# A change to a kernel

A Trainium2 kernel in Tile for eight cores. Each change is traced through the code before it is run; then its result is given, and at the end why.

## The inputs

From the reference program:

~~~python
kernel_name = 'mk_conv_preact_d2_conv_nchw192_c01b93'
~~~

The reference program's inputs, by name, type and shape, before any split over the cores:

~~~text
x: bfloat16 [32, 192, 64, 64]
L0_conv_w_qk: bfloat16 [384, 192, 1, 1]
L0_conv_b_qk: bfloat16 [384]
L0_conv_w_q5: bfloat16 [192, 1, 5, 5]
L0_conv_b_q5: bfloat16 [192]
L0_conv_w_k5: bfloat16 [192, 1, 5, 5]
L0_conv_b_k5: bfloat16 [192]
L0_conv_w_v: bfloat16 [192, 192, 1, 1]
L0_conv_b_v: bfloat16 [192]
L0_conv_w_cape: bfloat16 [192, 1, 5, 5]
L0_conv_b_cape: bfloat16 [192]
L1_conv_z: bfloat16 [1, 32, 55, 55]
L1_conv_W1: bfloat16 [64, 32]
L1_conv_b1: bfloat16 [64]
L1_conv_f1: bfloat16 [1, 64, 1, 1]
L1_conv_W2: bfloat16 [64, 64]
L1_conv_b2: bfloat16 [64]
L1_conv_f2: bfloat16 [1, 64, 1, 1]
L1_conv_W3: bfloat16 [192, 64]
L1_conv_deltas: bfloat16 [1, 192, 1, 1]
L1_conv_shift: bfloat16 [1, 192, 1, 1]
L1_conv_bias: bfloat16 [1, 192, 1, 1]
L1_conv_distance_map: bfloat16 [1, 1, 55, 55]
~~~

## The kernel

This version passes the check below. Parts that the changes do not touch are left out, as marked.

~~~python
from contextlib import ExitStack
import numpy as np
import ml_dtypes
import concourse.bass as bass
import concourse.tile as tile
from concourse import mybir
from concourse.libnrt import PhysicalAddress, get_dma_mask_from_physical, logical_to_physical_core_id
BF = mybir.dt.bfloat16
F32 = mybir.dt.float32
I32 = mybir.dt.int32
AF = mybir.ActivationFunctionType
ALU = mybir.AluOpType
AX = mybir.AxisListType
PE, ACT, POOL, DVE, SP = (mybir.EngineType.PE, mybir.EngineType.Activation, mybir.EngineType.Pool,
                          mybir.EngineType.DVE, mybir.EngineType.SP)
NI = 16
NC_ = 48
CH = 4
NP = CH * 32
NCK = NI // CH
UNIT_TIME = CH * 16 * 0.48 + 36 * 0.8
PAIRS = (4, 4, 4, 4, 4, 2, 1, 1)
E5 = 6 * 66
EK = 58 * 91
F5, FK = 64, 64
SCALE = 48 ** -0.5
MAGIC = 12582912.0
Z_LO, Z_HI = 1e-30, 1e25
def input_shard_spec():
    hd = ("core_a", "core_b")
    return {
        "x": ("hbm", None, None, None),
        "L0_conv_w_q5": (hd, None, None, None),
# ... lines 34 to 44 left out
    }
def _col(ap, n):
    return ap.flatten().rearrange("(p f) -> p f", p=n)
def _full(h):
    return h[tuple(slice(None) for _ in h.shape)]
def kernel(tc, ins, outs):
    nc = tc.nc
    I = {k: _full(v) for k, v in ins.items()}
# ... lines 53 to 70 left out
    r5_d = nc.dram_tensor("r5_d", [F5 + NC_ * 3 * E5 + 512], BF)
    rk_d = nc.dram_tensor("rk_d", [FK + NC_ * EK + 512], BF)
    x1_d = nc.dram_tensor("x1_d", [128, 8, NI, 192], BF)
    stage = [nc.dram_tensor(f"stage{g}", [2 * m, 8, 16, 4096], BF) for g, m in enumerate(PAIRS)]
    pid = nc.sync.partition_id()
    hd = pid // 2
    with tc.sbuf_pool(name="const", bufs=1) as cp:
        ident = cp.tile([128, 128], BF, name="ident")
        ones = cp.tile([128, 128], F32, name="ones")
        nc.vector.memset(ones[:], 1.0)
        qkb = cp.tile([128, 2], F32, name="qkb")
        nc.vector.memset(qkb[:], 0.0)
        st2 = cp.tile([128, NI * 8, 6], F32, name="st2")
        rsx = cp.tile([128, NI, 4], F32, name="rsx")
        nmx = cp.tile([128, NI, 4], F32, name="nmx")
        wt = cp.tile([97, NI, 2, 193], BF, name="wt")
        with ExitStack() as es, ExitStack() as ets, ExitStack() as eps:
            def pool(name, bufs=1, psum=False, stack=es):
                f = tc.psum_pool if psum else tc.sbuf_pool
                return stack.enter_context(f(name=name, bufs=bufs, reuse_waits="tile"))
            ems = ExitStack()
            ems.enter_context(tc.manual_schedule(engines={SP}))
            x1p, zp = pool("x1c"), pool("z")
            Zf = [zp.tile([128, NP * 193], BF, name=f"Z{k}") for k in range(2)]
            Z = [z[:].rearrange("p (n c) -> p n c", c=193) for z in Zf]
            pp1 = pool("gn1_ps", psum=True, stack=eps)
            pp2 = pool("setup_ps", psum=True, stack=eps)
            with tc.sbuf_pool(name="gn1", bufs=1) as gp:
                gn1(tc, nc, I, x, wt, ident, ident_d, gm_d, im_d, sel_d, hm_d, pid, hd, carve(Zf[0], 0, 128, [24576], BF),
                    gp, pp1, qkb, r5_d)
                filter_table(tc, nc, I, ident, Zf[1], gp, pp2, rk_d)
            eps.close()
            ap = pool("ap", 2)
            bp, xp = pool("bp", 2, stack=ets), pool("xp", stack=ets)
            atp = pool("at_ps", 1, True, eps)
            ebs = ExitStack()
            spp, abp = pool("sps_ps", 1, True, ebs), pool("ab_ps", 4, True, ebs)
            xts = [xp.tile([97, 2, 4096], BF, name=f"xt{k}") for k in range(2)]
            for t in xts:
                nc.vector.memset(t[96:97, 0, :], 1.0)
            t5s = {}
            def load_x(img):
                if img < NI:
                    nc.sync.dma_start(out=xts[img % 2][0:96, :, :], in_=x[img].rearrange("(k c) h w -> c k (h w)", k=2))
            def load_t5(k):
                if k < NCK * 12:
                    t5s[k] = bp.tile([128, 12 * E5], BF, name="t5", bufs=3)
                    n = 11 * E5 + 5 * 66 + 64
                    src = bass.AP(tensor=r5_d, offset=F5 + (k % 12) * 12 * E5 + 2, ap=[[66, 2], [-1, 64], [1, n]])
                    nc.sync.dma_start(out=t5s[k][:, 0:n], in_=src)
            ems.close()
            ems.enter_context(tc.manual_schedule(engines={SP, PE}))
            for k in range(2):
                load_x(k)
            for k in range(3):
                load_t5(k)
            def units(ck):
                return convs(tc, nc, ck, Z[ck % 2], wt, xts, load_x, load_t5, t5s, bp, abp)
            for _ in units(0):
                pass
            g = carve(Zf[0], 0, 128, [4, 2, NI, 192], BF)
            for ck in range(NCK):
                last = ck == NCK - 1
                if last:
                    ets.close()
                    ebs.close()
                    spp = pool("sps2_ps", 3, True, eps)
                    tkp = pool("tk", 3)
                    L = Long(nc, rk_d, tkp)
                    for k in range(NCK - 1):
                        load_g(nc, g, x1_d, None, k)
                    for k in range(3):
                        L.load(k)
                side = norm_g(nc, g, rsx, nmx, range(12), (nc.vector,)) if last else None
                x1 = attend(tc, nc, ck, Z[ck % 2], None if last else units(ck + 1), 1 if last else 0, ident, ones, qkb,
                            st2, rsx, nmx, x1_d, x1p, ap, atp, spp, side)
            ems.close()
            load_g(nc, g, None, x1, NCK - 1)
            for _ in norm_g(nc, g, rsx, nmx, range(12, 16), (nc.vector, nc.scalar)):
                pass
            x1 = carve(Zf[1], 0, 128, [8, NI, 192], BF)
            for jb in range(4):
                for r in range(2):
                    nc.sync.dma_start(out=x1[:, 4 * r + jb, :, :], in_=x1_d[:, 4 * r + jb, :, :])
            yp = pool("yp", 2)
            eps.close()
            L.run(tc, g, x1, ident, stage, out, yp, pool("l_ps", 2, True), pool("lt_ps", 4, True))
def carve(Z, off, parts, shape, dt):
    n = int(np.prod(shape)) * (2 if dt == F32 else 1)
    v = Z[0:parts, off:off + n]
    if dt == F32:
        v = v.bitcast(F32)
    names = ["a", "b", "c", "d"][:len(shape)]
    if len(shape) > 1:
        v = v.rearrange(f"p ({' '.join(names)}) -> p {' '.join(names)}", **dict(zip(names, shape)))
    return v
def load_g(nc, g, x1_d, x1l, ck):
    i4 = slice(ck * CH, ck * CH + CH)
    for r in range(2):
        for b in range(2):
            p = slice(64 * b, 64 * b + 64)
            if x1l is None:
                src = x1_d[p, 4 * r:4 * r + 4, i4, :]
            else:
                src = x1l[p, 4 * r:4 * r + 4].rearrange("p g i a c -> p g i (a c)")
            nc.sync.dma_start(out=g[64 * r:64 * r + 64, :, b, i4, :], in_=src)
def norm_g(nc, g, rsx, nmx, imgs, engs):
    k = 0
    for jb in range(4):
        for i in imgs:
            v = g[:, jb, :, i, :]
            eng = engs[k % len(engs)]
            k += 1
            if eng is nc.scalar:
                eng.activation(v, v, AF.Identity, bias=nmx[:, i, jb:jb + 1], scale=rsx[:, i, jb:jb + 1])
            else:
                eng.tensor_scalar(v, v, rsx[:, i, jb:jb + 1], nmx[:, i, jb:jb + 1], ALU.mult, ALU.add)
            yield
def gn1(tc, nc, I, x, wt, ident, ident_d, gm_d, im_d, sel_d, hm_d, pid, hd, own, gp, pp, qkb, r5_d):
    q = 6144
    for j in range(4):
        src = x[:, bass.ds(hd * 48, 48), :, :].rearrange("i (g c) h w -> i g (c h w)", g=8)
        nc.sync.dma_start(out=own[:, j * q:(j + 1) * q], in_=src[:, :, j * q:(j + 1) * q])
    nc.gpsimd.dma_start(out=ident[:], in_=ident_d[:, :])
    wr = gp.tile([96, 192], BF, name="wr")
    wqk = I["L0_conv_w_qk"].rearrange("o c a b -> o (c a b)")
    nc.sync.dma_start(out=wr[0:48, :], in_=wqk[bass.ds(hd * 48, 48), :])
    nc.sync.dma_start(out=wr[48:96, :], in_=wqk[bass.ds(hd * 48 + 192, 48), :])
    vr = gp.tile([48, 192], BF, name="vr")
    nc.gpsimd.dma_start(out=vr[:], in_=I["L0_conv_w_v"].rearrange("o c a b -> o (c a b)"))
    brow = gp.tile([1, 193], BF, name="brow")
    nc.vector.memset(brow[:], 1.0)
    bq = I["L0_conv_b_qk"].rearrange("(o c) -> o c", o=1)
    nc.sync.dma_start(out=brow[:, 0:48], in_=bq[:, bass.ds(hd * 48, 48)])
    nc.sync.dma_start(out=brow[:, 48:96], in_=bq[:, bass.ds(hd * 48 + 192, 48)])
    nc.gpsimd.dma_start(out=brow[:, 96:144], in_=I["L0_conv_b_v"].rearrange("(o c) -> o c", o=1))
    nc.gpsimd.dma_start(out=brow[:, 145:193], in_=I["L0_conv_b_cape"].rearrange("(o c) -> o c", o=1))
    gmt = gp.tile([128, 48], F32, name="gmt")
    nc.gpsimd.dma_start(out=gmt[:], in_=gm_d[:, :])
    imt = gp.tile([128, 16], F32, name="imt")
    nc.gpsimd.dma_start(out=imt[:], in_=im_d[:, :])
    hmt = gp.tile([128, 2], F32, name="hmt")
    nc.sync.dma_start(out=hmt[:], in_=hm_d[bass.ds(pid, 1), :].to_broadcast([128, 2]))
    selt = gp.tile([96, 2, 49], BF, name="selt")
    nc.sync.dma_start(out=selt[:], in_=sel_d[bass.ds(pid, 1), :, :].rearrange("o (k c) m -> (o c) k m", k=2))
    oneb = gp.tile([1, 16], BF, name="oneb")
    nc.vector.memset(oneb[:], 1.0)
    wT1 = gp.tile([96, 2, 144], BF, name="wT1")
    wps = pp.tile([96, 2, 144], BF, name="wps")
    for k in range(2):
        nc.tensor.transpose(wps[:, k, 0:96], wr[:, 96 * k:96 * k + 96], ident[0:96, 0:96])
        nc.tensor.transpose(wps[:, k, 96:144], vr[:, 96 * k:96 * k + 96], ident[0:48, 0:48])
    nc.vector.tensor_copy(wT1[:], wps[:])
    st = gp.tile([128, 36, 6], F32, name="st")
    mv = gp.tile([128, 2], F32, name="mv")
    mine = gp.tile([128, 2], F32, name="mine")
    every = gp.tile([128, 8, 2], F32, name="every")
    s2 = gp.tile([128, 2], F32, name="s2")
    nc.scalar.activation(own[:, 0:q], own[:, 0:q], AF.Identity, accum_out=s2[:, 0:1])
    nc.scalar.activation(own[:, 0:q], own[:, 0:q], AF.Square, accum_out=s2[:, 1:2])
    for j in range(36):
# ... lines 232 to 242 left out
    with tc.collective(replica_groups=[list(range(8))], shared_outs=[every[:]], sems=1) as cc:
        (recv,) = cc.sems
        inc = cc.remote_dma_broadcast_einops(every[:], mine[:], remote_sem=recv, repeat="R p f -> S p R f")
        cc.wait_inc(recv, inc, acquire=[every[:]])
    ev = every[:].rearrange("p (h b) f -> p h b f", b=2)
    half = gp.tile([128, 4, 2], F32, name="half")
    nc.vector.tensor_scalar(half[:], ev[:, :, 0, :], hmt[:, 0:1], None, ALU.mult)
    nc.vector.scalar_tensor_tensor(half[:], ev[:, :, 1, :], hmt[:, 1:2], half[:], ALU.mult, ALU.add)
    sps = pp.tile([96, 2, 2, 16], F32, name="sps")
    rs1 = gp.tile([96, 2, 16], F32, name="rs1")
    nm1 = gp.tile([96, 2, 16], BF, name="nm1")
    for f in range(2):
        spread = gp.tile([128, 4, 48], F32, name=f"spread{f}")
# ... lines 256 to 262 left out
    bps = pp.tile([16, 193], F32, name="bps")
# ... lines 264 to 266 left out
    bsb = gp.tile([16, 193], BF, name="bsb")
# ... lines 268 to 274 left out
    taps = gp.tile([48, 3, 25], BF, name="taps")
    for j, k in enumerate(("L0_conv_w_cape", "L0_conv_w_q5", "L0_conv_w_k5")):
        nc.gpsimd.dma_start(out=taps[:, j, :], in_=I[k].rearrange("c o h w -> c (o h w)"))
    b5 = gp.tile([128, 3], BF, name="b5")
# ... lines 279 to 283 left out
    r5 = gp.tile([48, 3, 6, 66], BF, name="r5")
# ... lines 285 to 288 left out
    zz = gp.tile([1, 512], BF, name="zz")
# ... lines 290 to 293 left out
def filter_table(tc, nc, I, ident, Z, sp, pp, rk_d):
    zt = carve(Z, 0, 32, [3025], BF)
    nc.scalar.dma_start(out=zt[:], in_=I["L1_conv_z"].rearrange("o c h w -> (o c) (h w)"))
    w1r = sp.tile([64, 32], BF, name="w1r")
    nc.scalar.dma_start(out=w1r[:], in_=I["L1_conv_W1"])
    w2r = sp.tile([64, 64], BF, name="w2r")
    nc.scalar.dma_start(out=w2r[:], in_=I["L1_conv_W2"])
    w3r = sp.tile([48, 64], BF, name="w3r")
    nc.scalar.dma_start(out=w3r[:], in_=I["L1_conv_W3"])
    pv = sp.tile([128, 4], BF, name="pv")
# ... lines 304 to 306 left out
    cv = sp.tile([48, 3], BF, name="cv")
# ... lines 308 to 311 left out
    zz = sp.tile([1, 512], BF, name="zz2")
    nc.vector.memset(zz[:], 0.0)
    fb = sp.tile([128, 4], F32, name="fb")
    inv = 1.0 / (2 * np.pi)
    for l in range(2):
        nc.vector.tensor_scalar(fb[:, 2 * l:2 * l + 1], pv[:, 2 * l + 1:2 * l + 2], inv, None, ALU.mult)
        nc.vector.tensor_tensor(fb[:, 2 * l + 1:2 * l + 2], fb[:, 2 * l:2 * l + 1], pv[:, 2 * l:2 * l + 1], ALU.mult)
    wT = sp.tile([128, 64 + 64 + 48], BF, name="wT")
    tps = pp.tile([128, 512], BF, name="tps")
    nc.tensor.transpose(tps[0:32, 0:64], w1r[:], ident[0:64, 0:64])
    for o in (0, 64):
        nc.tensor.transpose(tps[o:o + 64, 64:128], w2r[:], ident[0:64, 0:64])
        nc.tensor.transpose(tps[o:o + 64, 128:176], w3r[:], ident[0:48, 0:48])
    nc.vector.tensor_copy(wT[0:32, 0:64], tps[0:32, 0:64])
    nc.vector.tensor_copy(wT[:, 64:176], tps[:, 64:176])
    dec = sp.tile([48, 3], F32, name="dec")
    nc.vector.scalar_tensor_tensor(dec[:, 0:1], cv[:, 0:1], -1.0, cv[:, 0:1], ALU.mult, ALU.min)
    nc.vector.tensor_copy(dec[:, 1:3], cv[:, 1:3])
    rk = carve(Z, 6080, 48, [58, 91], BF)
    nc.gpsimd.memset(rk[:], 0.0)
    zv = zt[:].rearrange("c (h w) -> c w h", w=55)
    dv = dist[:].rearrange("c h w -> c w h")
    def wave(src_ps, l):
        a = sp.tile([128, 385], F32, name="a", bufs=2)
        nc.scalar.activation(a[:], src_ps, AF.Identity, bias=fb[:, 2 * l + 1:2 * l + 2], scale=fb[:, 2 * l:2 * l + 1])
        n = sp.tile([128, 385], F32, name="n", bufs=2)
        nc.gpsimd.tensor_scalar(n[:], a[:], MAGIC, MAGIC, ALU.add, ALU.subtract)
        r = sp.tile([128, 385], F32, name="r", bufs=2)
        nc.gpsimd.tensor_tensor(r[:], a[:], n[:], ALU.subtract)
        h = sp.tile([128, 385], BF, name=f"h{l}", bufs=2)
        nc.scalar.activation(h[:], r[:], AF.Sin, scale=6.283185)
        return h
    de = carve(Z, 11376, 48, [55, 55], F32)
    nc.scalar.activation(de[:], dv, AF.Exp, scale=dec[:, 0:1])
    for j in range(4):
        k0 = [7 * j, 27 + 7 * j]
        hp = pp.tile([128, 385], F32, name="hp")
        for s in range(2):
            nc.tensor.matmul(hp[64 * s:64 * s + 64, :], wT[0:32, 0:64], zv[:, k0[s]:k0[s] + 7, :], start=True, stop=True)
        h1 = wave(hp[:], 0)
        hp2 = pp.tile([128, 385], F32, name="hp2")
        for s in range(2):
            o = 64 * s
            nc.tensor.matmul(hp2[o:o + 64, :], wT[o:o + 64, 64:128], h1[o:o + 64, :], start=True, stop=True)
        h2 = wave(hp2[:], 1)
        for s in range(2):
            o = 64 * s
            kp = pp.tile([48, 385], F32, name="kp")
            nc.tensor.matmul(kp[:], wT[o:o + 64, 128:176], h2[o:o + 64, :], start=True, stop=True)
            nc.vector.scalar_tensor_tensor(rk[:, 2 + k0[s]:9 + k0[s], 0:55], de[:, k0[s]:k0[s] + 7, :], dec[:, 1:2],
                                           kp[:].rearrange("c (w h) -> c w h", w=7), ALU.add, ALU.mult)
    nc.vector.tensor_tensor(rk[:, 29, 27:28], rk[:, 29, 27:28], dec[:, 2:3], ALU.add)
    nc.scalar.dma_start(out=rk_d[0:FK].unsqueeze(0), in_=zz[0:1, 0:FK])
    nc.scalar.dma_start(out=rk_d[FK + NC_ * EK:FK + NC_ * EK + 512].unsqueeze(0), in_=zz[0:1, :])
    nc.scalar.dma_start(out=rk_d[FK:FK + NC_ * EK].rearrange("(c f) -> c f", c=48), in_=rk[:].rearrange("c s u -> c (s u)"))
def convs(tc, nc, ck, Z, wt, xts, load_x, load_t5, t5s, bp, abp):
    Zc = Z[:].rearrange("p (i a) c -> p c i a", a=32)
    for i in range(CH):
        img = ck * CH + i
        xt = xts[img % 2]
        xv = xt[:].rearrange("c k (h w) -> c k w h", w=64)
        for a2 in range(16):
            ps = abp.tile([128, 2, 193], F32, name="ab")
            for t in range(2):
                for b in range(2):
                    for k in range(2):
                        kk = 97 if k == 0 else 96
                        nc.tensor.matmul(ps[64 * b:64 * b + 64, t, :],
                                         xv[0:kk, k, 2 * (a2 * 2 + t) + 1 - b, :], wt[0:kk, img, k, :],
                                         start=(k == 0), stop=(k == 1))
            pos = i * 32 + a2 * 2
            if a2 % 2 == 0:
                nc.vector.tensor_copy(Z[:, pos:pos + 2, :], ps[:])
            else:
                nc.scalar.copy(Z[:, pos:pos + 2, :], ps[:])
            if a2 == 15:
                load_x(img + 2)
            yield 0.48
    for c4 in range(NC_ // 4):
        t5 = t5s[ck * 12 + c4]
        c0 = c4 * 4
        cape = bp.tile([128, NP, 4], BF, name="cape")
        cv_ = cape[:].rearrange("p n c -> p c n")
        for cv, zc in ((0, 96), (1, 0), (2, 48)):
            ps = abp.tile([128, 4, CH, 32], F32, name="ab")
            for ci in range(4):
                e = ci * 3 + cv
                for d in (0, 1, -1):
                    lo, hi = max(d, 0), 32 + min(d, 0)
                    for b in range(2):
                        s = 2 * (d + 1) + 1 - b
                        nc.tensor.matmul(ps[64 * b:64 * b + 64, ci, :, lo:hi],
                                         t5[:, e * E5 + s * 66:e * E5 + s * 66 + 64],
                                         Zc[:, zc + c0 + ci, :, lo - d:hi - d],
                                         start=(d == 0), stop=(d == -1))
            pf = ps[:].rearrange("p c i a -> p c (i a)")
# ... lines 408 to 417 left out
def attend(tc, nc, ck, Z, units, look, ident, ones, qkb, st2, rsx, nmx, x1_d, x1p, ap, atp, spp, side):
    x1 = x1p.tile([128, 8, CH, 32, 6], BF, name="x1")
    x1g = x1[:].rearrange("p g i a c -> p i a g c")
    rec_all = ap.tile([128, NP], F32, name="rec_all")
    qk, Ps, avs = {}, {}, {}
    def transposes(k):
        pos = k * 8
        tp = atp.tile([128, 2, 2, 256], BF, name="tp")
# ... lines 426 to 431 left out
        qT = ap.tile([128, 2, 256], BF, name="qT")
        kT = ap.tile([128, 2, 256], BF, name="kT")
# ... lines 434 to 436 left out
    def scores(h):
        wp = h % 2
        qT, kT = qk[h // 2]
        sps = spp.tile([128, 2, 512], F32, name="sps")
        for kt in range(2):
            for r in range(2):
                r0 = 64 * r
                nc.tensor.matmul(sps[:, r, kt * 256:kt * 256 + 256],
                                 kT[r0:r0 + 48, wp, kt * 128:kt * 128 + 128],
                                 qT[r0:r0 + 48, wp, :], start=True, stop=True)
        P = Ps[h] = ap.tile([128, 2, 512], BF, name="P")
        nc.scalar.activation(P[:], sps[:], AF.Exp, scale=SCALE)
    def values(h):
        k, wp = divmod(h, 2)
        pos = k * 8
        if wp == 0:
            avs[k] = atp.tile([128, 8, 64], F32, name="av")
        av, P = avs[k], Ps.pop(h)
# ... lines 455 to 468 left out
        o = ap.tile([128, 8, 8, 6], BF, name="o")
# ... lines 470 to 497 left out
    mm = ap.tile([128, 2], F32, name="mm")
    nc.vector.tensor_reduce(mm[:, 0:1], rec_all[:], AX.X, ALU.min)
    nc.vector.tensor_reduce(mm[:, 1:2], rec_all[:], AX.X, ALU.max)
    bad = ap.tile([128, 2], F32, name="bad")
    nc.vector.tensor_scalar(bad[:, 0:1], mm[:, 0:1], Z_LO, None, ALU.is_lt)
    nc.vector.tensor_scalar(bad[:, 1:2], mm[:, 1:2], Z_HI, None, ALU.is_gt)
    fps = atp.tile([1, 2], F32, name="av")
    nc.tensor.matmul(fps[:], ones[:, 0:1], bad[:], start=True, stop=True)
    fl = ap.tile([1, 1], I32, name="fl")
    fs = ap.tile([1, 1], F32, name="fs")
# ... lines 508 to 510 left out
    with tc.If(flag > 0):
        with tc.For_i(0, NP, 2) as pos:
            zw = ap.tile([128, 2, 193], BF, name="zw", bufs=1)
            nc.vector.tensor_copy(zw[:], Z[:, bass.ds(pos, 2), :])
            tp = atp.tile([64, 2, 256], BF, name="tp")
# ... lines 516 to 518 left out
            qkT = ap.tile([64, 2, 256], BF, name="qkT", bufs=1)
            nc.vector.tensor_scalar(qkT[:, 0, :], tp[:, 0, :], qkb[0:64, 0:1], None, ALU.add)
            nc.vector.tensor_copy(qkT[:, 1, :], tp[:, 1, :])
            sps = spp.tile([128, 2, 512], F32, name="sps")
            for qt in range(2):
                nc.tensor.matmul(sps[:, 0, qt * 256:qt * 256 + 256], qkT[0:48, 0, qt * 128:qt * 128 + 128], qkT[0:48, 1, :], start=True, stop=True)
            mx = ap.tile([128, 2], F32, name="mx", bufs=1)
# ... lines 526 to 528 left out
            P = ap.tile([128, 2, 256], BF, name="fP", bufs=1)
            for qt in range(2):
                nc.scalar.activation(P[:, qt, :], fs2[:, qt, :], AF.Exp, bias=mx[:, qt:qt + 1], scale=SCALE)
            ptp = atp.tile([128, 2, 2, 128], BF, name="tp")
# ... lines 533 to 535 left out
            PT = ap.tile([128, 2, 2, 128], BF, name="fPT", bufs=1)
            nc.vector.tensor_copy(PT[:], ptp[:])
            av = atp.tile([128, 2, 64], F32, name="av")
# ... lines 539 to 541 left out
            rec = ap.tile([128, 2], F32, name="frec", bufs=1)
            nc.vector.reciprocal(rec[:], av[:, :, 48])
            o = ap.tile([128, 2, 48], F32, name="fo", bufs=1)
            nc.vector.tensor_tensor(o[:], av[:, :, 0:48], rec[:].unsqueeze(2).to_broadcast([128, 2, 48]), ALU.mult)
            x1f = x1[:].rearrange("p g i a c -> p (i a) g c")
            nc.vector.tensor_tensor(x1f[:, bass.ds(pos, 2)], o[:].rearrange("p a (g c) -> p a g c", g=8),
                                    zw[:, :, 145:193].rearrange("p a (g c) -> p a g c", g=8), ALU.add)
        for i in range(CH):
            stats(nc, st2, x1, ck, i)
    nc.sync.dma_start(out=x1_d[:, :, ck * CH:ck * CH + CH, :], in_=x1[:].rearrange("p g i a c -> p g i (a c)"))
    n = CH * 8
    stv = st2[:, ck * n:ck * n + n, :].rearrange("p n (e f) -> p n e f", e=2)
    s12 = ap.tile([128, 2, n], F32, name="s12", bufs=1)
    tmp = ap.tile([128, n, 2], F32, name="tmp", bufs=1)
    tq = ap.tile([128, n], F32, name="tq", bufs=1)
    nc.vector.tensor_tensor(s12[:, 0, :], stv[:, :, 0, 1], stv[:, :, 1, 1], ALU.add)
    nc.vector.tensor_tensor(tmp[:], stv[:, :, :, 1], stv[:, :, :, 1], ALU.mult)
    nc.vector.tensor_scalar(tmp[:], tmp[:], 96.0, None, ALU.mult)
    nc.vector.tensor_tensor(tmp[:], tmp[:], stv[:, :, :, 2], ALU.add)
    nc.vector.tensor_tensor(s12[:, 1, :], tmp[:, :, 0], tmp[:, :, 1], ALU.add)
    tot = atp.tile([128, 2, n], F32, name="av")
    nc.tensor.matmul(tot[:], ones[:], s12[:], start=True, stop=True)
    mean = ap.tile([128, n], F32, name="mean", bufs=1)
    var = ap.tile([128, n], F32, name="var", bufs=1)
    rs = ap.tile([128, n], F32, name="rs", bufs=1)
    nc.vector.tensor_scalar(mean[:], tot[:, 0, :], 1.0 / 256, None, ALU.mult)
    nc.vector.tensor_scalar(var[:], tot[:, 1, :], 1.0 / (192 * 128), None, ALU.mult)
    nc.vector.tensor_tensor(tq[:], mean[:], mean[:], ALU.mult)
    nc.vector.tensor_tensor(var[:], var[:], tq[:], ALU.subtract)
    nc.vector.tensor_scalar(var[:], var[:], 0.0, 1e-5, ALU.max, ALU.add)
    nc.scalar.activation(rs[:], var[:], AF.Sqrt)
    nc.vector.reciprocal(rs[:], rs[:])
    nc.vector.scalar_tensor_tensor(mean[:], mean[:], -1.0, rs[:], ALU.mult, ALU.mult)
    for r in range(2):
        p = slice(64 * r, 64 * r + 64)
        i4 = slice(ck * CH, ck * CH + CH)
        nc.vector.tensor_copy(rsx[p, i4, :], rs[p, :].rearrange("p (i g) -> p i g", g=8)[:, :, 4 * r:4 * r + 4])
        nc.vector.tensor_copy(nmx[p, i4, :], mean[p, :].rearrange("p (i g) -> p i g", g=8)[:, :, 4 * r:4 * r + 4])
    return x1
def stats(nc, st2, x1, ck, i):
    for gr in range(8):
        nc.vector.bn_stats(st2[:, (ck * CH + i) * 8 + gr, :], x1[:, gr, i, :, :].rearrange("p a c -> p (a c)"))
class Long:
    def __init__(self, nc, rk_d, pool):
        self.nc, self.pool, self.tiles = nc, pool, {}
        rk = pool.tile([48, EK], BF, name="rk", bufs=1)
        nc.sync.dma_start(out=rk[:], in_=rk_d[FK:FK + NC_ * EK].rearrange("(c f) -> c f", c=48))
        self.rk = rk[:]
        self.row = self.rk.ap[0][0]
    def load(self, c):
        if c < 24:
            n = 54 * 91 + 64
            self.tiles[c] = tk = self.pool.tile([128, n], BF, name="tk")
            src = bass.AP(tensor=self.rk.tensor, offset=self.rk.offset + c * self.row + 27 + 2 * 91,
                          ap=[[24 * self.row, 2], [-1, 64], [1, n]])
            self.nc.scalar.dma_start(out=tk[:], in_=src)
    def run(self, tc, g, x1, ident, stage, out, yp, pp, tp_):
        nc, node = self.nc, 128
        def send_rank(q, c0, m, r):
            v = out[(q % 2) * 16:(q % 2) * 16 + 16, (q // 2) * 48 + r * 24 + c0:(q // 2) * 48 + r * 24 + c0 + m, :, :]
            return v.rearrange("i c h w -> c i (h w)")
        cc = None
        with tc.collective(replica_groups=[list(range(8))], shared_outs=[s[:, :, :, :] for s in stage], sems=len(PAIRS)) as cc:
            self.body(tc, nc, node, cc, g, x1, ident, stage, out, yp, pp, tp_, send_rank)
    def body(self, tc, nc, node, cc, g, x1, ident, stage, out, yp, pp, tp_, send_rank):
        x1v = x1.rearrange("p (r j) i (a c) -> p r j i a c", r=2, c=6)
        gv = g.rearrange("p j b i (a c) -> p j b i a c", c=6)
        starts = [sum(PAIRS[:k]) for k in range(len(PAIRS))]
        def drain(grp):
            for arm in tc.SwitchCoreId([POOL, SP], n=node):
                base = arm.logical - arm.logical % 8
                if arm.logical % 8:
                    continue
                total = 0
                for q in range(1, 8):
                    src = logical_to_physical_core_id(base + q, 0)
                    total += bin(get_dma_mask_from_physical(src, int(arm))).count("1")
                cc.wait_inc(cc.sems[grp], total, acquire=[stage[grp][:, :, :, :]])
                m = PAIRS[grp]
                ov = out.rearrange("(b i) (h c) y x -> c h (b i) (y x)", b=2, h=4)
                for r in range(2):
                    for j in range(m):
                        c = r * 24 + starts[grp] + j
                        src = stage[grp][r * m + j]
                        nc.sync.dma_start(out=ov[c, 1:4], in_=src[2:8].rearrange("(h b) i f -> h (b i) f", b=2))
                        nc.sync.dma_start(out=ov[c, 0, 16:32], in_=src[1])
        for grp, m in enumerate(PAIRS):
            yg = yp.tile([128, 32, 2, m, NI], BF, name="yg")
            for jj in range(m):
                c = starts[grp] + jj
                jb, cc_ = c // 6, c % 6
                tk = self.tiles[c]
                ps = pp.tile([128, 2, NI, 32], F32, name="ps")
                ds_ = [0] + [s * d for d in range(1, 28) for s in (1, -1)]
                for k, d in enumerate(ds_):
                    for b in range(2):
                        bi = b if d % 2 == 0 else 1 - b
                        e = (d + b - bi) // 2
                        lo, hi = max(e, 0), 32 + min(e, 0)
                        for r in range(2):
                            nc.tensor.matmul(ps[64 * b:64 * b + 64, r, :, lo:hi],
                                             tk[64 * r:64 * r + 64, (d + 27) * 91:(d + 27) * 91 + 64],
                                             gv[64 * r:64 * r + 64, jb, bi, :, lo - e:hi - e, cc_],
                                             start=(k == 0), stop=(k == len(ds_) - 1))
                self.load(c + 3)
                nc.vector.tensor_tensor(yg[:, :, :, jj, :].rearrange("p a r i -> p r i a"), ps[:],
                                        x1v[:, :, jb, :, :, cc_], ALU.add)
            yt = yp.tile([32 * m, 4096], BF, name="yt", bufs=1)
            yo = yt[:].rearrange("p (h a q) -> p a q h", a=32, q=2)
            for a8 in range(4):
                tps = tp_.tile([32 * m, 8, 2, 64], BF, name="tps")
                for a in range(8):
                    nc.tensor.transpose(tps[:, a].rearrange("p b h -> p (b h)"),
                                        yg[:, a8 * 8 + a].rearrange("p r j i -> p (r j i)"), ident[:])
                nc.scalar.copy(yo[:, a8 * 8:a8 * 8 + 8, ::-1, :], tps[:])
            for arm in tc.SwitchCoreId([POOL, SP], n=node):
                base = arm.logical - arm.logical % 8
                q = arm.logical % 8
                if q == 0:
                    if grp == 0:
                        cc.wait_entry_barrier(synchronizes=[stage[0][:, :, :, :]])
                    for r in range(2):
                        nc.sync.dma_start(out=send_rank(0, starts[grp], m, r), in_=yt[16 * m * r:16 * m * (r + 1), :])
                else:
                    dst = logical_to_physical_core_id(base, 0)
                    pa = PhysicalAddress.from_phys(dst)
                    cc.remote_dma(stage[grp][:, q], yt[:], remote_sem=cc.sems[grp], pid=pa.pnc, routing_id=pa.rid,
                                  dma_engine_mask=get_dma_mask_from_physical(int(arm), dst))
            drain(grp)
~~~

## The check

Each version is built for the chip and then run in the instruction-level simulator with its race detector on. The run must end, and the outputs must be finite and agree with the reference within bounds. A version can fail by a data race, a semaphore race, a deadlock, NaN or inf, wrong values, a read of memory that it has not written, or a refusal by the build. The simulator fills memory that was never written with NaN and refuses most reads of bytes that still belong to an earlier tile. Tile gives a tile its slot at its first write; tiles of one tag take their slots in the order in which the code first writes them, while other ready work may be reordered; a deadlock over slots is found when the kernel is built. The race detector takes semaphore waits and drains, with what follows from them, as order. Queue order serves between TensorE's matmuls and transposes, except in the row-tile case below; on another engine it does not order a compute instruction's write after an earlier compute instruction's read, whatever the distance. It also counts as data races, when nothing orders them, two engines on one PSUM bank and 32-partition quadrant, reads included; two matmuls from different row tiles of one tiling mode into one bank and quadrant; and two Pool instructions in which different Q7 cores both read or both write the same 16 partitions, the cores being counted from each operand's start partition. A wait on an engine's compute instruction covers its earlier compute instructions. Most reads of SBUF or PSUM bytes last written under another tensor's name are refused, padding included.

## Change 1, to the kernel above

~~~diff
--- before.py
+++ after.py
@@ -19,7 +19,7 @@
 NP = CH * 32
 NCK = NI // CH
 UNIT_TIME = CH * 16 * 0.48 + 36 * 0.8
-PAIRS = (4, 4, 4, 4, 4, 2, 1, 1)
+QUADS = (2, 2, 2, 2, 2, 1, 1)
 E5 = 6 * 66
 EK = 58 * 91
 F5, FK = 64, 64
@@ -71,7 +71,7 @@
     r5_d = nc.dram_tensor("r5_d", [F5 + NC_ * 3 * E5 + 512], BF)
     rk_d = nc.dram_tensor("rk_d", [FK + NC_ * EK + 512], BF)
     x1_d = nc.dram_tensor("x1_d", [128, 8, NI, 192], BF)
-    stage = [nc.dram_tensor(f"stage{g}", [2 * m, 8, 16, 4096], BF) for g, m in enumerate(PAIRS)]
+    stage = [nc.dram_tensor(f"stage{g}", [4 * m, 8, 16, 4096], BF) for g, m in enumerate(QUADS)]
     pid = nc.sync.partition_id()
     hd = pid // 2
     with tc.sbuf_pool(name="const", bufs=1) as cp:
@@ -83,7 +83,8 @@
         st2 = cp.tile([128, NI * 8, 6], F32, name="st2")
         rsx = cp.tile([128, NI, 4], F32, name="rsx")
         nmx = cp.tile([128, NI, 4], F32, name="nmx")
-        wt = cp.tile([97, NI, 2, 193], BF, name="wt")
+        wtf = cp.tile([128, NI * 2 * 193], BF, name="wt")
+        wt = wtf[0:97, :].rearrange("p (i k c) -> p i k c", i=NI, k=2)
         with ExitStack() as es, ExitStack() as ets, ExitStack() as eps:
             def pool(name, bufs=1, psum=False, stack=es):
                 f = tc.psum_pool if psum else tc.sbuf_pool
@@ -136,25 +137,27 @@
                     ebs.close()
                     spp = pool("sps2_ps", 3, True, eps)
                     tkp = pool("tk", 3)
-                    L = Long(nc, rk_d, tkp)
+                    L = Long(nc, rk_d, tkp, wtf)
                     for k in range(NCK - 1):
                         load_g(nc, g, x1_d, None, k)
                     for k in range(3):
                         L.load(k)
-                side = norm_g(nc, g, rsx, nmx, range(12), (nc.vector,)) if last else None
+                side = norm_g(nc, g, L.gs, rsx, nmx, 0, 12, (0, 2, 1, 3)) if last else None
                 x1 = attend(tc, nc, ck, Z[ck % 2], None if last else units(ck + 1), 1 if last else 0, ident, ones, qkb,
                             st2, rsx, nmx, x1_d, x1p, ap, atp, spp, side)
             ems.close()
             load_g(nc, g, None, x1, NCK - 1)
-            for _ in norm_g(nc, g, rsx, nmx, range(12, 16), (nc.vector, nc.scalar)):
+            for _ in norm_g(nc, g, L.gs, rsx, nmx, 12, 16, (0, 2, 1, 3)):
                 pass
-            x1 = carve(Zf[1], 0, 128, [8, NI, 192], BF)
-            for jb in range(4):
+            xr = carve(Zf[1], 0, 128, [4, 2, NI, 192], BF)
+            for j in range(2):
                 for r in range(2):
-                    nc.sync.dma_start(out=x1[:, 4 * r + jb, :, :], in_=x1_d[:, 4 * r + jb, :, :])
-            yp = pool("yp", 2)
+                    for b in range(2):
+                        for h in range(2):
+                            nc.sync.dma_start(out=xr[64 * h:64 * h + 64, 2 * r + b, j, :, :],
+                                              in_=x1_d[64 * b:64 * b + 64, 4 * r + 2 * h + j, :, :])
             eps.close()
-            L.run(tc, g, x1, ident, stage, out, yp, pool("l_ps", 2, True), pool("lt_ps", 4, True))
+            L.run(tc, g, xr, x1, ap, ident, stage, out, pool("l_ps", 2, True), pool("le_ps", 1, True), pool("lt_ps", 3, True))
 def carve(Z, off, parts, shape, dt):
     n = int(np.prod(shape)) * (2 if dt == F32 else 1)
     v = Z[0:parts, off:off + n]
@@ -174,18 +177,16 @@
             else:
                 src = x1l[p, 4 * r:4 * r + 4].rearrange("p g i a c -> p g i (a c)")
             nc.sync.dma_start(out=g[64 * r:64 * r + 64, :, b, i4, :], in_=src)
-def norm_g(nc, g, rsx, nmx, imgs, engs):
-    k = 0
-    for jb in range(4):
-        for i in imgs:
+def norm_g(nc, g, gs, rsx, nmx, i0, i1, order):
+    for n, jb in enumerate(order):
+        for i in range(i0, i1):
             v = g[:, jb, :, i, :]
-            eng = engs[k % len(engs)]
-            k += 1
-            if eng is nc.scalar:
-                eng.activation(v, v, AF.Identity, bias=nmx[:, i, jb:jb + 1], scale=rsx[:, i, jb:jb + 1])
+            if i0 and i % 2:
+                nc.scalar.activation(v, v, AF.Identity, bias=nmx[:, i, jb:jb + 1], scale=rsx[:, i, jb:jb + 1])
             else:
-                eng.tensor_scalar(v, v, rsx[:, i, jb:jb + 1], nmx[:, i, jb:jb + 1], ALU.mult, ALU.add)
+                nc.vector.tensor_scalar(v, v, rsx[:, i, jb:jb + 1], nmx[:, i, jb:jb + 1], ALU.mult, ALU.add)
             yield
+        nc.gpsimd.tensor_tensor(gs[:, jb, i0:i1, :], g[:, jb, 0, i0:i1, :], g[:, jb, 1, i0:i1, :], ALU.add)
 def gn1(tc, nc, I, x, wt, ident, ident_d, gm_d, im_d, sel_d, hm_d, pid, hd, own, gp, pp, qkb, r5_d):
     q = 6144
     for j in range(4):
@@ -358,9 +359,14 @@
             o = 64 * s
             kp = pp.tile([48, 385], F32, name="kp")
             nc.tensor.matmul(kp[:], wT[o:o + 64, 128:176], h2[o:o + 64, :], start=True, stop=True)
-            nc.vector.scalar_tensor_tensor(rk[:, 2 + k0[s]:9 + k0[s], 0:55], de[:, k0[s]:k0[s] + 7, :], dec[:, 1:2],
-                                           kp[:].rearrange("c (w h) -> c w h", w=7), ALU.add, ALU.mult)
-    nc.vector.tensor_tensor(rk[:, 29, 27:28], rk[:, 29, 27:28], dec[:, 2:3], ALU.add)
+            kv = kp[:].rearrange("c (w h) -> c w h", w=7)
+            for par in range(2):
+                f = (k0[s] + par) % 2
+                n = (8 - f) // 2
+                row = 2 + 28 * par + (k0[s] + f) // 2
+                nc.vector.scalar_tensor_tensor(rk[:, row:row + n, 0:55], de[:, k0[s] + f:k0[s] + 7:2, :], dec[:, 1:2],
+                                               kv[:, f:7:2, :], ALU.add, ALU.mult)
+    nc.vector.tensor_tensor(rk[:, 43, 27:28], rk[:, 43, 27:28], dec[:, 2:3], ALU.add)
     nc.scalar.dma_start(out=rk_d[0:FK].unsqueeze(0), in_=zz[0:1, 0:FK])
     nc.scalar.dma_start(out=rk_d[FK + NC_ * EK:FK + NC_ * EK + 512].unsqueeze(0), in_=zz[0:1, :])
     nc.scalar.dma_start(out=rk_d[FK:FK + NC_ * EK].rearrange("(c f) -> c f", c=48), in_=rk[:].rearrange("c s u -> c (s u)"))
@@ -582,31 +588,39 @@
     for gr in range(8):
         nc.vector.bn_stats(st2[:, (ck * CH + i) * 8 + gr, :], x1[:, gr, i, :, :].rearrange("p a c -> p (a c)"))
 class Long:
-    def __init__(self, nc, rk_d, pool):
-        self.nc, self.pool, self.tiles = nc, pool, {}
+    def __init__(self, nc, rk_d, pool, wtf):
+        self.nc, self.pool, self.tiles, self.wtf = nc, pool, {}, wtf
         rk = pool.tile([48, EK], BF, name="rk", bufs=1)
         nc.sync.dma_start(out=rk[:], in_=rk_d[FK:FK + NC_ * EK].rearrange("(c f) -> c f", c=48))
         self.rk = rk[:]
         self.row = self.rk.ap[0][0]
-    def load(self, c):
-        if c < 24:
-            n = 54 * 91 + 64
-            self.tiles[c] = tk = self.pool.tile([128, n], BF, name="tk")
-            src = bass.AP(tensor=self.rk.tensor, offset=self.rk.offset + c * self.row + 27 + 2 * 91,
-                          ap=[[24 * self.row, 2], [-1, 64], [1, n]])
-            self.nc.scalar.dma_start(out=tk[:], in_=src)
-    def run(self, tc, g, x1, ident, stage, out, yp, pp, tp_):
-        nc, node = self.nc, 128
-        def send_rank(q, c0, m, r):
-            v = out[(q % 2) * 16:(q % 2) * 16 + 16, (q // 2) * 48 + r * 24 + c0:(q // 2) * 48 + r * 24 + c0 + m, :, :]
-            return v.rearrange("i c h w -> c i (h w)")
-        cc = None
-        with tc.collective(replica_groups=[list(range(8))], shared_outs=[s[:, :, :, :] for s in stage], sems=len(PAIRS)) as cc:
-            self.body(tc, nc, node, cc, g, x1, ident, stage, out, yp, pp, tp_, send_rank)
-    def body(self, tc, nc, node, cc, g, x1, ident, stage, out, yp, pp, tp_, send_rank):
-        x1v = x1.rearrange("p (r j) i (a c) -> p r j i a c", r=2, c=6)
+        gs = pool.tile([128, 4, NI, 192], BF, name="gs", bufs=1)
+        self.gs = gs[:]
+    def load(self, k):
+        q, odd = k // 2, k % 2
+        if q < 12:
+            n = (26 + odd) * 91 + 64
+            tk = self.pool.tile([128, 2, 27 * 91 + 64], BF, name="tk")
+            for h in range(2):
+                src = bass.AP(tensor=self.rk.tensor,
+                              offset=self.rk.offset + (q + 12 * h) * self.row + 27 + (2 + 28 * (1 - odd)) * 91,
+                              ap=[[24 * self.row, 2], [-1, 64], [1, n]])
+                self.nc.scalar.dma_start(out=tk[:, h, 0:n], in_=src)
+            self.tiles[k] = tk
+    def run(self, tc, g, xr, x1, ap, ident, stage, out, pp, ep, tp_):
+        node = 128
+        with tc.collective(replica_groups=[list(range(8))], shared_outs=[s[:, :, :, :] for s in stage], sems=len(QUADS)) as cc:
+            self.body(tc, self.nc, node, cc, g, xr, x1, ap, ident, stage, out, pp, ep, tp_)
+    def body(self, tc, nc, node, cc, g, xr, x1, ap, ident, stage, out, pp, ep, tp_):
         gv = g.rearrange("p j b i (a c) -> p j b i a c", c=6)
-        starts = [sum(PAIRS[:k]) for k in range(len(PAIRS))]
+        gsv = self.gs.rearrange("p j i (a c) -> p j i a c", c=6)
+        xv = xr.rearrange("p (r b) j i (a c) -> p r b j i a c", r=2, c=6)
+        x1f = x1[:].rearrange("p g i a c -> p (g i a c)")
+        yflat = x1f[:, 0:4096]
+        yt_all = self.wtf[:, 0:4096]
+        sums = [v.rearrange("p (k m) -> p k m", k=28) for v in (x1f[:, 4096:4096 + 28 * 64], self.wtf[:, 4096:4096 + 28 * 64])]
+        starts = [sum(QUADS[:k]) for k in range(len(QUADS))]
+        ov = out.rearrange("(b i) (h c) y x -> c h (b i) (y x)", b=2, h=4)
         def drain(grp):
             for arm in tc.SwitchCoreId([POOL, SP], n=node):
                 base = arm.logical - arm.logical % 8
@@ -617,54 +631,82 @@
                     src = logical_to_physical_core_id(base + q, 0)
                     total += bin(get_dma_mask_from_physical(src, int(arm))).count("1")
                 cc.wait_inc(cc.sems[grp], total, acquire=[stage[grp][:, :, :, :]])
-                m = PAIRS[grp]
-                ov = out.rearrange("(b i) (h c) y x -> c h (b i) (y x)", b=2, h=4)
+                m = QUADS[grp]
+                for k in range(4 * m):
+                    h, r, j = k // (2 * m), k // m % 2, k % m
+                    c = r * 24 + h * 12 + starts[grp] + j
+                    src = stage[grp][k]
+                    nc.sync.dma_start(out=ov[c, 1:4], in_=src[2:8].rearrange("(h b) i f -> h (b i) f", b=2))
+                    nc.sync.dma_start(out=ov[c, 0, 16:32], in_=src[1])
+        def product(e0, weight, moving, extra=None):
+            ps = pp.tile([128, 2, NI, 32], F32, name="ps")
+            es = [0] + [v for d in range(1, 15) for v in (d, -d) if v >= e0 and v < 14]
+            for e in es:
+                lo, hi = max(e, 0), 32 + min(e, 0)
+                for h in range(2):
+                    for r in range(2):
+                        p = slice(64 * r, 64 * r + 64)
+                        nc.tensor.matmul(ps[64 * h:64 * h + 64, r, :, lo:hi], weight(h, e)[p], moving(h)[p, :, lo - e:hi - e],
+                                         start=(e == es[0]), stop=(e == es[-1]))
+                        if extra is not None and e < 0:
+                            nc.tensor.matmul(extra[64 * h:64 * h + 64, r, :], weight(h, e)[p], moving(h)[p, :, -1 - e],
+                                             start=(e == -1), stop=(e == -14))
+            return ps
+        for grp, m in enumerate(QUADS):
+            yg = yflat[:, 0:64 * 2 * m * NI].rearrange("p (a w r j i) -> p w r j i a", a=32, w=2, r=2, j=m)
+            for jj in range(m):
+                q = starts[grp] + jj
+                j6, c6 = q // 6, q % 6
+                t0, t1 = self.tiles.pop(2 * q), self.tiles.pop(2 * q + 1)
+                for h in range(2):
+                    nc.vector.tensor_tensor(sums[h][:, 0:27], self.win(t0, h, 0, 27), self.win(t1, h, 1, 27), ALU.add)
+                    nc.gpsimd.tensor_copy(sums[h][:, 27:28], self.win(t1, h, 0, 1))
+                s0 = [ap.tile([128, 2, 512], BF, name="P") for _ in range(2)]
+                s0 = [t[:].rearrange("p a b -> p (a b)").bitcast(F32).rearrange("p (i a) -> p i a", i=NI) for t in s0]
+                p0 = product(-13, lambda h, e: t0[:, h, (e + 13) * 91:(e + 13) * 91 + 64], lambda h: gv[:, 2 * h + j6, 1, :, :, c6])
                 for r in range(2):
-                    for j in range(m):
-                        c = r * 24 + starts[grp] + j
-                        src = stage[grp][r * m + j]
-                        nc.sync.dma_start(out=ov[c, 1:4], in_=src[2:8].rearrange("(h b) i f -> h (b i) f", b=2))
-                        nc.sync.dma_start(out=ov[c, 0, 16:32], in_=src[1])
-        for grp, m in enumerate(PAIRS):
-            yg = yp.tile([128, 32, 2, m, NI], BF, name="yg")
-            for jj in range(m):
-                c = starts[grp] + jj
-                jb, cc_ = c // 6, c % 6
-                tk = self.tiles[c]
-                ps = pp.tile([128, 2, NI, 32], F32, name="ps")
-                ds_ = [0] + [s * d for d in range(1, 28) for s in (1, -1)]
-                for k, d in enumerate(ds_):
-                    for b in range(2):
-                        bi = b if d % 2 == 0 else 1 - b
-                        e = (d + b - bi) // 2
-                        lo, hi = max(e, 0), 32 + min(e, 0)
-                        for r in range(2):
-                            nc.tensor.matmul(ps[64 * b:64 * b + 64, r, :, lo:hi],
-                                             tk[64 * r:64 * r + 64, (d + 27) * 91:(d + 27) * 91 + 64],
-                                             gv[64 * r:64 * r + 64, jb, bi, :, lo - e:hi - e, cc_],
-                                             start=(k == 0), stop=(k == len(ds_) - 1))
-                self.load(c + 3)
-                nc.vector.tensor_tensor(yg[:, :, :, jj, :].rearrange("p a r i -> p r i a"), ps[:],
-                                        x1v[:, :, jb, :, :, cc_], ALU.add)
-            yt = yp.tile([32 * m, 4096], BF, name="yt", bufs=1)
-            yo = yt[:].rearrange("p (h a q) -> p a q h", a=32, q=2)
+                    nc.scalar.copy(s0[r], p0[:, r])
+                    nc.vector.tensor_tensor(yg[:, 0, r, jj], p0[:, r], xv[:, r, 1, j6, :, :, c6], ALU.add)
+                self.load(2 * q + 3)
+                ex = ep.tile([128, 2, NI], F32, name="ex")
+                p1 = product(-14, lambda h, e: t1[:, h, (e + 14) * 91:(e + 14) * 91 + 64], lambda h: gv[:, 2 * h + j6, 0, :, :, c6], ex)
+                for r in range(2):
+                    ye = yg[:, 0, r, jj]
+                    nc.vector.tensor_tensor(s0[r], s0[r], p1[:, r], ALU.add)
+                    nc.vector.tensor_tensor(ye[:, :, 1:32], ye[:, :, 1:32], p1[:, r, :, 0:31], ALU.add)
+                    nc.vector.tensor_tensor(ye[:, :, 0], ye[:, :, 0], ex[:, r, :], ALU.add)
+                self.load(2 * q + 4)
+                p2 = product(-14, lambda h, e: sums[h][:, (e + 13) % 28, :], lambda h: gsv[:, 2 * h + j6, :, :, c6])
+                for r in range(2):
+                    nc.vector.tensor_tensor(s0[r], p2[:, r], s0[r], ALU.subtract)
+                    nc.vector.tensor_tensor(yg[:, 1, r, jj], s0[r], xv[:, r, 0, j6, :, :, c6], ALU.add)
+            n = 32 * m
+            yt = yt_all[0:2 * n, :]
+            yc = yflat[:, 0:64 * n].rearrange("p (a f) -> p a f", a=32)
             for a8 in range(4):
-                tps = tp_.tile([32 * m, 8, 2, 64], BF, name="tps")
+                tps = tp_.tile([128, 8, 2, 64], BF, name="tps")
                 for a in range(8):
-                    nc.tensor.transpose(tps[:, a].rearrange("p b h -> p (b h)"),
-                                        yg[:, a8 * 8 + a].rearrange("p r j i -> p (r j i)"), ident[:])
-                nc.scalar.copy(yo[:, a8 * 8:a8 * 8 + 8, ::-1, :], tps[:])
+                    nc.tensor.transpose(tps[0:2 * n, a].rearrange("p b h -> p (b h)"), yc[:, a8 * 8 + a, :], ident[:])
+                for w in range(2):
+                    for h in range(2):
+                        yo = yt[n * h:n * h + n].rearrange("p (y a w) -> p a w y", a=32, w=2)
+                        nc.scalar.copy(yo[:, a8 * 8:a8 * 8 + 8, w, :], tps[n * w:n * w + n, :, h, :])
             for arm in tc.SwitchCoreId([POOL, SP], n=node):
                 base = arm.logical - arm.logical % 8
                 q = arm.logical % 8
                 if q == 0:
                     if grp == 0:
                         cc.wait_entry_barrier(synchronizes=[stage[0][:, :, :, :]])
-                    for r in range(2):
-                        nc.sync.dma_start(out=send_rank(0, starts[grp], m, r), in_=yt[16 * m * r:16 * m * (r + 1), :])
+                    for k in range(4):
+                        c0 = (k % 2) * 24 + (k // 2) * 12 + starts[grp]
+                        nc.sync.dma_start(out=ov[c0:c0 + m, 0, 0:16], in_=yt[16 * m * k:16 * m * k + 16 * m, :])
                 else:
                     dst = logical_to_physical_core_id(base, 0)
                     pa = PhysicalAddress.from_phys(dst)
-                    cc.remote_dma(stage[grp][:, q], yt[:], remote_sem=cc.sems[grp], pid=pa.pnc, routing_id=pa.rid,
+                    cc.remote_dma(stage[grp][:, q], yt, remote_sem=cc.sems[grp], pid=pa.pnc, routing_id=pa.rid,
                                   dma_engine_mask=get_dma_mask_from_physical(int(arm), dst))
             drain(grp)
+    @staticmethod
+    def win(t, h, k, n):
+        v = t[:, h, k * 91:k * 91 + 64]
+        return bass.AP(tensor=v.tensor, offset=v.offset, ap=[v.ap[0], [91, n], [1, 64]])
~~~

### Trace

1. The hunks in order.
- `QUADS` sums to 2·5+1+1 = 12. `stage` becomes [4m,8,16,4096].
- `wt` becomes a view of `wtf` [128, 6176].
- The kernel hunk passes `wtf` and `L.gs`, lays out `xr` in Zf[1], drops `yp`, and opens PSUM pools of 2, 1 and 3 buffers.
- `norm_g` adds a Pool sum into `gs`.
- `filter_table` splits rows by tap parity.
- `Long` allocates `gs`, loads half tables (tag `tk`, 3 slots), and computes three products with an extra tile `ex`. It reuses `x1` and `wtf` as scratch and reorders output, sends and drains.

2. Filter rows. `f = (k0[s] + par) % 2` makes k0+f have parity par. For k0=0, par=0: f=0, n=4, rows 2..5, source 0,2,4,6. For k0=7, par=0: f=1, n=3, taps 8,10,12, rows 6..8. For k0=48, par=1: f=1, taps 49,51,53, rows 54..56. Even table indices (odd d) fill rows 2..29 and odd indices (even d) fill rows 30..56. The centre index 27 goes to row 2+28+13 = 43, matching `rk[:, 43, 27:28]`. Index 27 is written twice with one value, as before.

3. Loads. Odd k starts at row 2, n = 27·91+64 = 2521. Even k starts at row 30, n = 2430. The highest source element for even k is 27+30·91+2429 = 5186, below 5278. The highest partition is q+12+24 = 47. `win(t1, h, 1, 27)` ends at 2521+27·91+63 = 5041 for h=1, the last element of 5042. `win(t0, h, 0, 27)` needs 2430 elements, exactly what was written.

4. Could `tk` slots deadlock? Tiles 0,1,2 are loaded up front. `self.load(2 * q + 3)` for q=0 reuses the slot of tile 0, whose readers (sums and p0) are already traced. `load(2*q+4)` reuses tile 1's slot after p1 is traced. At q=5 these are tiles 13 and 14. At q=11 they are 25 and 26, both refused by `q < 12`. No cycle.

5. Algebra. Half b=1 holds even columns and b=0 odd ones. With E for even taps and O for d=2e+1, Y_even[a] = (E·Xe)[a] + (O·Xo)[a-1], and Y_odd = (E+O)(Xe+Xo) − E·Xe − O·Xo. `product(-13, ...)` takes half 1; `product(-14, ...)` takes half 0. `sums[h][:, (e + 13) % 28, :]` maps e=-14 to 27, where `win(t1, h, 0, 1)` was copied. The shifted add uses columns 0..30, and column 0 gets `ex` = Σ O_e Xo[-1-e], whose columns run 0..13. The intended arithmetic is right.

6. PSUM size. `ps` is 4096 B, two banks, two slots: 4 banks. `ex` takes 1 and `tps` 3: 8 in all. It fits.

7. Row tiles in `ps`: r=0 contracts partitions 0..63 and writes `ps[..., r, ...]` in its first bank, while r=1 contracts 64..127 and writes the second (16·32·4 = 2048 B each). The row tiles therefore use separate banks, and h picks different output quadrants.

8. Do the row tiles stay apart in `ex` too? `ex = ep.tile([128, 2, NI], F32, name="ex")` is 2·16·4 = 128 B per partition: one bank for both r. The writes are `nc.tensor.matmul(extra[64 * h:64 * h + 64, r, :], weight(h, e)[p], moving(h)[p, :, -1 - e], ...)` with `p = slice(64 * r, 64 * r + 64)`. At q=0, e=-1, h=0:
- r=0: row tile at 0, output partitions 0..63, bytes 0..63.
- r=1: row tile at 64, output partitions 0..63, bytes 64..127 of the same bank.
Both have K=64 and M=64, hence one tiling mode. Only `ps` matmuls lie between them, with no wait. The Trainium skill, in its PSUM page, reports that two TensorE writes from different row tiles of one tiling mode into one bank and quadrant raise a collision; disjoint columns do not help. Tile gives two TensorE instructions queue order only, and queue order does not serve across row tiles. The pair repeats at e=-2 to e=-14 and for h=1. This is met on every schedule.

9. The same lines have a second effect. `start=(e == -1)` is issued for r=0 and then r=1 on the same quadrants. The PSUM page states that a first matmul clears the written bits of the whole bank over its quadrants. The r=1 start clears r=0's bits, so at e=-2 the r=0 matmul overwrites its e=-1 partial. Column 0 of the even outputs would lose a term for r=0. On a chip that would be wrong values.

10. PSUM readers: `nc.scalar.copy(s0[r], p0[:, r])` and the vector add read one bank. Tile serializes two engines on one bank of a tensor, so this pair is ordered.

11. Scratch. `x1f` has 8·4·32·6 = 6144 elements; `yflat` and sums end at 5888. `wtf` sums end at 5888 of 6176. Rows 97..127 of `wtf` receive sums or `yt` before being read. The bytes keep one tensor name. `s0` uses two `P` slots of 2048 B, exactly 512 F32.

12. SBUF. `gs` is 24576 B; the removed `yp` held 2·8192+8192 = 24576 B. Each `tk` grows from 9956 to 10084 B, so about 384 B in all. Printed tiles at 32 B rounding: const 16736, Z 98816, x1 12288, ap 16352, tk/rk/gs 65472, total 209664 against about 212,800. Some `ap` tiles may be in left-out lines, leaving a small unresolved margin.

13. Pool operands all start at partition 0 and none is in PSUM. The final `gs` instruction of each `norm_g` follows its last yield. Whether attend exhausts `side` lies in left-out lines, so nothing is charged to it.

14. Output. For m=2, n=64: transposed rows are w·64+(r,j,i), and copies place half h at n·h. `k = (h r j)` in drain and `c0 = (k % 2) * 24 + (k // 2) * 12` agree with it. For m=1, n=32 gives legal quadrant starts. `xr[64*h.., 2*r+b, j]` reads group 4r+2h+j, matching `j6` and half h.

15. Ranking. The certain fault is step 8, which the race detector should report when the first `ex` matmuls of both row tiles run. Step 9 is a second effect of the same lines. A build refusal over space is possible but weakly supported. The forecast is a data race in PSUM.

Verdict before the run: it fails with a data race (chance of passing: 4 in 100).

### Result

The version failed with a data race.

~~~text
concourse.bass_interp.WorkerRaceCondition: Worker process crashed during simulation: 1 (exit code 1), 2 (exit code 1), 3 (exit code 1), 4 (exit code 1), 5 (exit code 1), 6 (exit code 1), 7 (exit code 1), 8 (exit code 1)
Worker 1 raised bass_rust.PsumBankConflict: PSUM bank conflict (core 0): PE WRITE(ex_12543) and the earlier PE WRITE(ex_12543) both use PSUM bank 4, partitions 0-31, and nothing orders them: the earlier instruction is PE instruction #18496 and engine PE is only synchronized with PE instructions through #18260. PSUM collision: two Tensor Engine matmuls from different row tiles (stationary operands at SBUF partitions 0 and 64, tiling mode 64x64) write the same PSUM bank quadrant (partitions 0-63 and 0-63) without ordering. The PE array runs different row tiles of one tiling mode concurrently; on [cut]
Prior Instruction I-12554 :  PE Matmult out=[dt.float32@ex_12543_set:[[32, 64], [1, 16]]] in=[dt.bfloat16@Z0_116_set:[[24704, 64], [192, 16]], dt.bfloat16@tk_10990_set+1183:[[5042, 64], [1, 64]]] start_tensor_calc=True stop_tensor_calc=False tile_size=(64, 64) tile_position=(0, 0) ldweights=False  layer=timed_kernel
Current Instruction I-12556 :  PE Matmult out=[dt.float32@ex_12543_set+16:[[32, 64], [1, 16]]] in=[dt.bfloat16@Z0_116_set+1581056:[[24704, 64], [192, 16]], dt.bfloat16@tk_10990_set+323871:[[5042, 64], [1, 64]]] start_tensor_calc=True stop_tensor_calc=False tile_size=(64, 64) tile_position=(64, 0) ldweights=False  layer=timed_kernel
Prior Instruction Traceback:
File "kernel.py", line 160, in kernel
L.run(tc, g, xr, x1, ap, ident, stage, out, pool("l_ps", 2, True), pool("le_ps", 1, True), pool("lt_ps", 3, True))
File "kernel.py", line 613, in run
self.body(tc, self.nc, node, cc, g, xr, x1, ap, ident, stage, out, pp, ep, tp_)
File "kernel.py", line 672, in b
~~~

## Trying a fix

Step 8 found this fault. The two `ex_12543` writes, I-12554 and I-12556, come from row tiles (0, 0) and (64, 0), 16 elements apart in bank 4. Separate banks for r=0 and r=1 cure it and step 9; one `tps` buffer must make room.

~~~diff
--- before.py
+++ after.py
@@ -158,5 +158,5 @@
                                               in_=x1_d[64 * b:64 * b + 64, 4 * r + 2 * h + j, :, :])
             eps.close()
-            L.run(tc, g, xr, x1, ap, ident, stage, out, pool("l_ps", 2, True), pool("le_ps", 1, True), pool("lt_ps", 3, True))
+            L.run(tc, g, xr, x1, ap, ident, stage, out, pool("l_ps", 2, True), pool("le_ps", 1, True), pool("lt_ps", 2, True))
 def carve(Z, off, parts, shape, dt):
     n = int(np.prod(shape)) * (2 if dt == F32 else 1)
@@ -650,5 +650,5 @@
                                          start=(e == es[0]), stop=(e == es[-1]))
                         if extra is not None and e < 0:
-                            nc.tensor.matmul(extra[64 * h:64 * h + 64, r, :], weight(h, e)[p], moving(h)[p, :, -1 - e],
+                            nc.tensor.matmul(extra[64 * h:64 * h + 64, r, 0:NI], weight(h, e)[p], moving(h)[p, :, -1 - e],
                                              start=(e == -1), stop=(e == -14))
             return ps
@@ -669,5 +669,5 @@
                     nc.vector.tensor_tensor(yg[:, 0, r, jj], p0[:, r], xv[:, r, 1, j6, :, :, c6], ALU.add)
                 self.load(2 * q + 3)
-                ex = ep.tile([128, 2, NI], F32, name="ex")
+                ex = ep.tile([128, 2, 512], F32, name="ex")
                 p1 = product(-14, lambda h, e: t1[:, h, (e + 14) * 91:(e + 14) * 91 + 64], lambda h: gv[:, 2 * h + j6, 0, :, :, c6], ex)
                 for r in range(2):
@@ -675,5 +675,5 @@
                     nc.vector.tensor_tensor(s0[r], s0[r], p1[:, r], ALU.add)
                     nc.vector.tensor_tensor(ye[:, :, 1:32], ye[:, :, 1:32], p1[:, r, :, 0:31], ALU.add)
-                    nc.vector.tensor_tensor(ye[:, :, 0], ye[:, :, 0], ex[:, r, :], ALU.add)
+                    nc.vector.tensor_tensor(ye[:, :, 0], ye[:, :, 0], ex[:, r, 0:NI], ALU.add)
                 self.load(2 * q + 4)
                 p2 = product(-14, lambda h, e: sums[h][:, (e + 13) % 28, :], lambda h: gsv[:, 2 * h + j6, :, :, c6])
~~~

The stride of r in `ex` becomes 2048 B, so each row tile owns one bank and its start no longer clears the other's bits. PSUM comes to 4 + 2 + 2 = 8 banks. Only 16 columns of each bank are written, and only those are read. What may still show is a left-out end of `side` in attend, or bfloat16 rounding in `sums` and `gs` against the bounds. Neither seems likelier than a pass. Chance of passing: 72 in 100.

The patched version passed the check.

The pass confirms that a bank for each r in `ex` closes the reported race and that the outputs stay within bounds; the patched version was not run on a chip. The patch cures the fault and adds no wait between the `ex` matmuls of the two row tiles. It gives up the third `tps` buffer. Two separately named one-bank tiles, one for each r, would be another way.

## Why change 1 failed

The rule is in the message and in the Trainium skill's PSUM page: two matmuls from different row tiles of one tiling mode may not write one bank and quadrant without order, and TensorE queue order gives none across row tiles.

A chip would be harmed. That page measured error 1004 for such writes at 4 or more fp32 columns, and here there are 16.

The kernel before the change had no `ex`, and its `ps` already put each r in its own bank.

The trace in hindsight. The forecast was right, and step 8 decided it. Step 9's lost term for r=0 is a second fault by the PSUM page. The failing run stopped at the race, so no run showed it alone; the patched version lacks it, because each r has its own bank. Reaching simulation settles the space doubt of step 12, whose sum of 209664 recounts correctly although part of `attend` is left out. It also bears out step 4 on slot deadlock. Step 13's doubt about `side` rests on left-out lines; the patched version's pass settles it for the simulator.

To carry over. When a change adds a PSUM tile whose parts are written by matmuls from different row tiles of one tiling mode, check that no two of them write one bank and 32-partition quadrant without a wait between them; disjoint columns and TensorE queue order do not separate them. A bank for each row tile is one way. Check also whether one part's `start` clears the other's written bits while its sum is still open, and recount the eight banks.
